# A change to a kernel

A Trainium2 kernel in Tile. Each change is traced through the code before it is run; then its result is given, and at the end why.

## The inputs

The reference program's inputs, by name, type and shape:

~~~text
L0_attn_x: float32 [2, 2048, 256]
L0_attn_W_attn: float32 [256, 768]
L0_attn_b_attn: float32 [768]
L0_attn_W_proj: float32 [256, 256]
L0_attn_b_proj: float32 [256]
L0_attn_omega: float32 [16, 128]
L0_ffn_Wg: float32 [4, 256]
L0_ffn_bg: float32 [4]
L0_ffn_Wi: float32 [1024, 256]
L0_ffn_Wo: float32 [256, 1024]
L0_ffn_A: float32 [4, 4, 256]
L0_ffn_B: float32 [4, 1024, 4]
L0_c: float32 [2, 256]
L0_wmod: float32 [256, 1536]
~~~

## The kernel

This version passes the check below.

~~~python
import math
from contextlib import ExitStack
import concourse.bass as bass
import concourse.tile as tile
from concourse import mybir
from concourse.masks import make_identity, make_lower_triangular, make_upper_triangular
from concourse._compat import with_exitstack
FP = mybir.dt.float32
AF = mybir.ActivationFunctionType
ALU = mybir.AluOpType
AX = mybir.AxisListType
P = 128
NH = 16
DH = 16
LN_EPS = 1e-5
DEN_EPS = 1e-6
def keep_written_order(tc):
    before = {}
    order = mybir.DependencyInfo(mybir.DependencyClass.NoSync, mybir.DependencyReason.DATA)
    for ins in list(tc.nc.cur_bb.bb.instructions):
        if ins.engine in before:
            tc.add_manual_dep(ins, before[ins.engine].name, order, reason="written order")
        before[ins.engine] = ins
@with_exitstack
def kernel_body(
    ctx: ExitStack,
    tc: tile.TileContext,
    x: bass.AP,
    w_attn: bass.AP,
    b_attn: bass.AP,
    w_proj: bass.AP,
    b_proj: bass.AP,
    omega: bass.AP,
    wgT: bass.AP,
    bg: bass.AP,
    wiT: bass.AP,
    woT: bass.AP,
    aT: bass.AP,
    bT: bass.AP,
    cT: bass.AP,
    wmod: bass.AP,
    out: bass.AP,
):
    nc = tc.nc
    B, T, C = x.shape
    KC = C // P
    M = omega.shape[1]
    E = wgT.shape[1]
    ER = aT.shape[1]
    R_ = ER // E
    F = wiT.shape[1]
    NF = F // P
    TB = 512
    NT = TB // P
    NBLK = T // TB
    NG = 4
    HG = NH // NG
    HW = 2 * DH
    CH = 8
    CG = P // 4
    W0, RHO = ER, ER + 1
    TH = TB // 2
    RG = 4
    assert M == P and KC == 2 and C == NH * DH and ER + 2 <= HW and RG * HW == P
    const = ctx.enter_context(tc.tile_pool(name="const", bufs=1))
    work = ctx.enter_context(tc.tile_pool(name="work", bufs=2))
    dram = ctx.enter_context(
        tc.tile_pool(name="dram", bufs=2, space=bass.MemoryType.DRAM)
    )
    psum = ctx.enter_context(tc.tile_pool(name="psum", bufs=4, space=bass.MemoryType.PSUM))
    def mm_tile(name):
        return psum.tile([P, TB], FP, tag="mm", name=name)
    def side_tile(name):
        return psum.tile([P, TB], FP, tag="side", name=name, bufs=2)
    N = B * NBLK
    st = {}
    def load(i, pieces=1):
        b, blk = divmod(i, NBLK)
        xt = work.tile([P, NT, C], FP, tag="xt", name=f"xt{i}", bufs=5)
        src = x[b, blk * TB : (blk + 1) * TB, :].rearrange("(t p) c -> p t c", p=P)
        n = NT // pieces
        for t in range(0, NT, n):
            nc.sync.dma_start(xt[:, t : t + n, :], src[:, t : t + n, :])
        st[i] = {"x": xt}
    w_sb = const.tile([P, KC, 3 * C], FP, name="w_sb")
    wi_sb = const.tile([P, KC, F], FP, name="wi_sb")
    wga_sb = const.tile([P, KC, E + ER], FP, name="wga_sb")
    bg_bc = const.tile([P, E], FP, name="bg_bc")
    bqk = const.tile([P, 4], FP, name="bqk")
    bv_bc = const.tile([P, C], FP, name="bv_bc")
    lb_sb = const.tile([P, F], FP, name="lb_sb")
    los = [const.tile([P, NT, RG, HW], FP, name=f"los{n}") for n in range(2)]
    om = const.tile([P, M], FP, name="om")
    wp_g = [const.tile([P, KC, C], FP, name=f"wp_g{b}") for b in range(B)]
    wo_g = [const.tile([P, NF, C], FP, name=f"wo_g{b}") for b in range(B)]
    bp_g = [const.tile([P, C], FP, name=f"bp_g{b}") for b in range(B)]
    modT = const.tile([P, 12, B], FP, name="modT")
    scale1 = const.tile([P, 2, KC, B], FP, name="scale1")
    ct_sb = const.tile([P, KC, B], FP, name="ct_sb")
    nc.sync.dma_start(ct_sb, cT.rearrange("(k p) b -> p k b", p=P))
    load(0, NT)
    wm = []
    for n in range(6):
        wm.append(work.tile([P, KC, C], FP, tag="g", name=f"wm{n}", bufs=NF))
    wmv = wmod.rearrange("(k p) n -> p k n", p=P)
    wav = w_attn.rearrange("(k p) n -> p k n", p=P)
    for n in (0, 1):
        nc.scalar.dma_start(wm[n], wmv[:, :, n * C : (n + 1) * C])
    cs = const.tile([P, KC, B], FP, name="cs")
    sig = const.tile([P, KC, B], FP, name="sig")
    nc.scalar.activation(sig, ct_sb, AF.Exp, scale=-1.0)
    nc.scalar.dma_start(bqk, b_attn[0 : 2 * C].rearrange("(c p) -> p c", p=P))
    for n in (1, 0):
        nc.scalar.dma_start(w_sb[:, :, n * C : (n + 1) * C], wav[:, :, n * C : (n + 1) * C])
    nc.vector.memset(om, -0.5)
    nc.vector.tensor_scalar_add(sig, sig, 1.0)
    nc.vector.reciprocal(sig, sig)
    nc.vector.tensor_mul(cs, ct_sb, sig)
    for j in range(HG):
        nc.sync.dma_start(om[2 * DH * j : 2 * DH * j + DH, :], omega)
    nc.sync.dma_start(w_sb[:, :, 2 * C : 3 * C], wav[:, :, 2 * C : 3 * C])
    nc.sync.dma_start(bv_bc, b_attn[2 * C : 3 * C].partition_broadcast(P))
    load(1)
    ident = const.tile([P, P], FP, name="ident")
    make_identity(nc, ident)
    lnm = const.tile([P, 1], FP, name="lnm")
    nc.vector.memset(lnm, -0.5 * math.log(M))
    mhalf = const.tile([P, NT], FP, name="mhalf")
    nc.vector.memset(mhalf, -0.5)
    def twice(ap):
        return ap.rearrange("p (j d) -> p j d", d=DH).unsqueeze(2).to_broadcast([P, HG, 2, DH])
    def halves(ap):
        return ap.rearrange("p (j s d) -> p j s d", s=2, d=DH)
    dup = work.tile([P, 2, P], FP, tag="rho", name="dup", bufs=1)
    for g in range(2):
        nc.gpsimd.tensor_copy(halves(dup[:, g, :]), twice(ident[:, g * P // 2 : (g + 1) * P // 2]))
    second_row = work.tile([P, P], FP, tag="kt", name="second_row")
    nc.vector.memset(halves(second_row[:])[:, :, 0, :], 0.0)
    nc.vector.memset(halves(second_row[:])[:, :, 1, :], 1.0)
    on_second = const.tile([P, 2], FP, name="on_second")
    nc.vector.tensor_mul(second_row, second_row, ident)
    nc.vector.tensor_reduce(on_second[:, 0:1], second_row, AX.X, ALU.add)
    nc.vector.tensor_scalar(on_second[:, 1:2], on_second[:, 0:1], -1.0, 1.0, ALU.mult, ALU.add)
    causal = [const.tile([P, P], FP, name=f"causal{n}") for n in range(2)]
    make_upper_triangular(nc, causal[0], val=1.0, diag=True)
    make_lower_triangular(nc, causal[1], val=1.0, diag=True)
    pa = [psum.tile([P, TB], FP, tag=f"pa{n}", name=f"pa{n}", bufs=1) for n in range(2)]
    spread = const.tile([2 * HW, P], FP, name="spread")
    tie = const.tile([P, E, E], FP, name="tie")
    csb = []
    def constants():
        for n in range(2):
            nc.vector.memset(pa[n], 0.0)
            nc.gpsimd.memset(los[n], 0.0)
        for b in range(B):
            csb.append(work.tile([P, KC, P], FP, tag="r", name=f"csb{b}"))
            nc.vector.tensor_copy(csb[b], cs[:, :, b : b + 1].to_broadcast([P, KC, P]))
        for n, w in ((0, W0), (1, RHO)):
            r0 = n * HW
            nc.vector.tensor_copy(
                spread[r0 : r0 + HW, :],
                ident[r0 : r0 + HW, r0 + w : r0 + w + 1].to_broadcast([HW, P]),
            )
        nc.vector.memset(tie, 0.0)
        for e in range(1, E):
            nc.vector.memset(tie[:, e, 0:e], 1.0)
    def load_more(s):
        if s == 0:
            for n in (3, 4, 2, 5):
                nc.sync.dma_start(wm[n], wmv[:, :, n * C : (n + 1) * C])
        elif s == 1:
            for b in range(B):
                nc.sync.dma_start(wp_g[b], w_proj.rearrange("(k p) n -> p k n", p=P))
                nc.sync.dma_start(bp_g[b], b_proj.partition_broadcast(P))
        elif s == 4:
            nc.sync.dma_start(wga_sb[:, :, 0:E], wgT.rearrange("(k p) n -> p k n", p=P))
            nc.sync.dma_start(wga_sb[:, :, E : E + ER], aT.rearrange("(k p) n -> p k n", p=P))
            nc.sync.dma_start(bg_bc, bg.partition_broadcast(P))
        elif s == 5:
            nc.sync.dma_start(wo_g[0], woT.rearrange("(k p) n -> p k n", p=P))
        elif s == 6:
            for j in range(RG):
                nc.sync.dma_start(lb_sb[HW * j : HW * j + ER, :], bT)
        elif s == 8:
            nc.sync.dma_start(wi_sb, wiT.rearrange("(k p) n -> p k n", p=P))
        elif s == 9:
            nc.sync.dma_start(wo_g[1], woT.rearrange("(k p) n -> p k n", p=P))
    def columns(which):
        pm = mm_tile(f"pm{which}")
        pmv = pm[:, 0 : 4 * B].rearrange("p (n b) -> p n b", b=B)
        for n in range(4):
            for k in range(KC):
                nc.tensor.matmul(
                    pmv[:, n, :],
                    wm[3 * which + n // 2][:, k, (n % 2) * P : (n % 2 + 1) * P],
                    cs[:, k, :],
                    start=(k == 0),
                    stop=(k == KC - 1),
                )
        nc.vector.tensor_copy(modT[:, 6 * which : 6 * which + 4, :], pmv)
        nc.vector.tensor_scalar_add(
            scale1[:, which], modT[:, 6 * which + 2 : 6 * which + 4, :], 1.0
        )
    def gate(b, gi):
        pg = mm_tile(f"pg{b}_{gi}")
        for k in range(KC):
            nc.tensor.matmul(
                pg[:, 0:C], csb[b][:, k, :], wm[2 + 3 * gi][:, k, :],
                start=(k == 0), stop=(k == KC - 1),
            )
        gt2 = work.tile([P, 2, C], FP, tag="rho", name=f"gate{b}_{gi}", bufs=1)
        sgn, row = gt2[:, 0, :], gt2[:, 1, :]
        nc.vector.tensor_scalar(sgn, pg[:, 0:C], 0.0, 2.0, ALU.is_ge, ALU.mult)
        nc.vector.tensor_scalar_add(sgn, sgn, -1.0)
        nc.vector.tensor_mul(row, pg[:, 0:C], sgn)
        nc.vector.scalar_tensor_tensor(row, row, 0.25, sgn, ALU.max, ALU.mult)
        if gi == 0:
            nc.vector.tensor_mul(
                wp_g[b], wp_g[b], row.unsqueeze(1).to_broadcast([P, KC, C])
            )
            nc.vector.tensor_mul(bp_g[b], bp_g[b], row)
        else:
            rows_g[b] = row
    rows_g = {}
    def gate_wo(b, f0, f1):
        for f in range(f0, f1, 2):
            nc.vector.tensor_mul(
                wo_g[b][:, f : f + 2, :], wo_g[b][:, f : f + 2, :],
                rows_g[b].unsqueeze(1).to_broadcast([P, 2, C]),
            )
    def ln_stats(src, nm):
        stats = work.tile([P, NT, 6], FP, tag="stats", name=f"stats{nm}")
        mv = work.tile([P, NT, 2], FP, tag="mv", name=f"mv{nm}")
        for t in range(NT):
            nc.vector.bn_stats(stats[:, t, :], src[:, t, :])
            nc.vector.bn_aggr(mv[:, t, :], stats[:, t, :])
        rstd = work.tile([P, NT], FP, tag="rstd", name=f"rstd{nm}")
        nc.vector.tensor_scalar_add(rstd, mv[:, :, 1], LN_EPS)
        nc.gpsimd.tensor_tensor(rstd, rstd, mhalf, ALU.pow)
        return mv, rstd
    def ln_apply(src, mv, rstd, nm):
        xh = work.tile([P, NT, C], FP, tag="xh", name=f"xh{nm}", bufs=1)
        for t in range(NT):
            nc.vector.tensor_scalar(
                xh[:, t, :], src[:, t, :], mv[:, t, 0:1], rstd[:, t : t + 1],
                ALU.subtract, ALU.mult,
            )
        return xh
    def to_channels(src, dst, b, which, nm):
        for k in range(KC):
            pt = (mm_tile if which else side_tile)(f"pt{nm}_{k}")
            for t in range(NT):
                nc.tensor.transpose(
                    pt[:, t * P : (t + 1) * P], src[:, t, k * P : (k + 1) * P], ident
                )
            parts = ((0, 1), (1, -1)) if which == 0 else ((None, 1),)
            for odd, step in parts:
                out, ins = (
                    ap if odd is None else
                    ap.rearrange("p (a o u) -> p a o u", o=2, u=P)[:, :, odd, :]
                    for ap in (dst[:, k, :], pt[:])
                )
                nc.vector.tensor_scalar(
                    out if step > 0 else out[:, :, ::-1], ins,
                    scale1[:, which, k, b : b + 1],
                    modT[:, 6 * which + k, b : b + 1],
                    ALU.mult, ALU.add,
                )
    def norm1_stats(i):
        st[i]["ln"] = ln_stats(st[i]["x"], f"a{i}")
    def norm1(i):
        s = st[i]
        s["xh"] = ln_apply(s["x"], *s["ln"], f"a{i}")
    def add_bias(i):
        s = st[i]
        nc.gpsimd.tensor_add(
            s["x"], s["x"], bp_g[i // NBLK][:].unsqueeze(1).to_broadcast([P, NT, C])
        )
    def channels1(i):
        s = st[i]
        s["hT"] = work.tile([P, KC, TB], FP, tag="hT", name=f"hT{i}", bufs=1)
        to_channels(s["xh"], s["hT"], i // NBLK, 0, f"a{i}")
        s["feat"], s["qd"] = {}, {}
    def query_key(i, n):
        s = st[i]
        pq = side_tile(f"pq{i}_{n}")
        for k in range(KC):
            nc.tensor.matmul(
                pq, w_sb[:, k, n * P : (n + 1) * P], s["hT"][:, k, :],
                start=(k == 0), stop=(k == KC - 1),
            )
        qs = work.tile([P, 2, TB], FP, tag="qs", name=f"qs{i}_{n}")
        nc.vector.tensor_scalar(
            qs[:, 0, :], pq, bqk[:, n : n + 1], 1.0 / math.sqrt(DH), ALU.add, ALU.mult
        )
        nc.scalar.activation(qs[:, 1, :], qs[:, 0, :], AF.Square)
        qd = dram.tile([2 * HG, 2, DH, TB], FP, tag="qd", name=f"qd{i}_{n}", bufs=4)
        nc.sync.dma_start(qd[:, 0], qs[:, 0, :])
        if i == 0:
            nc.scalar.dma_start(qd[:, 1], qs[:, 1, :])
        else:
            nc.sync.dma_start(qd[:, 1], qs[:, 1, :])
        s["qd"][n] = qd
    def bias_twice():
        pb = mm_tile("pb")
        for g in range(2):
            nc.tensor.matmul(pb[:, 4 * g : 4 * g + 4], dup[:, g, :], bqk, start=True, stop=True)
        st["bias"] = const.tile([P, 2, 4], FP, name="bias_twice")
        nc.vector.tensor_copy(st["bias"], pb[:, 0:8].rearrange("p (g n) -> p g n", n=4))
    def weights_twice(g, side, tag):
        wd = work.tile([P, KC, P], FP, tag=tag, name=f"wd{g}{side}", bufs=2 if tag == "y" else 1)
        c0 = side * C + g * P // 2
        for k in range(KC):
            nc.gpsimd.tensor_copy(halves(wd[:, k, :]), twice(w_sb[:, k, c0 : c0 + P // 2]))
        st["wd", g, side] = wd
    def features_at_once(g, side, tag):
        s = st[0]
        pq = mm_tile(f"pd{g}{side}")
        for k in range(KC):
            nc.tensor.matmul(
                pq, st["wd", g, side][:, k, :], s["hT"][:, k, :],
                start=(k == 0), stop=(k == KC - 1),
            )
        z = work.tile(
            [P, 2, TB], FP, tag=tag, name=f"z{g}{side}", bufs=2 if tag == "qs" else 1
        )
        nc.vector.tensor_scalar(
            z[:, 0, :], pq, st["bias"][:, g, 2 * side : 2 * side + 1], 1.0 / math.sqrt(DH),
            ALU.add, ALU.mult,
        )
        nc.scalar.activation(
            z[:, 1, :], z[:, 0, :], AF.Identity, scale=on_second[:, 0:1], bias=on_second[:, 1:2]
        )
        f = work.tile([P, TB], FP, tag=f"f{side}{g}", name=f"f0_{side}{g}", bufs=1)
        nc.vector.tensor_mul(f, z[:, 0, :], z[:, 1, :])
        s["feat"][side, g] = f
    def reload(i, n, hf):
        side, g = divmod(2 * n + hf, NG)
        f = work.tile([P, TB], FP, tag=f"f{side}{g}", name=f"f{i}_{side}{g}", bufs=1)
        nc.sync.dma_start(f, st[i]["qd"][n][hf * HG : (hf + 1) * HG].rearrange("j s d t -> (j s d) t"))
        st[i]["feat"][side, g] = f
    def values(i, t):
        s = st[i]
        if t == 0:
            s["v"] = work.tile([P, NT, NH, HW], FP, tag="v", name=f"v{i}")
            nc.gpsimd.memset(s["v"][:, :, :, DH:HW], 1.0)
        pv = side_tile(f"pv{i}_{t}")
        for k in range(KC):
            nc.tensor.matmul(
                pv[:, 0:C], s["hT"][:, k, t * P : (t + 1) * P], w_sb[:, k, 2 * C : 3 * C],
                start=(k == 0), stop=(k == KC - 1),
            )
        nc.vector.tensor_add(
            s["v"][:, t, :, 0:DH],
            pv[:, 0:C].rearrange("p (h d) -> p h d", d=DH),
            bv_bc[:].rearrange("p (h d) -> p h d", d=DH),
        )
    S, phi, turned, staged, y = {}, {}, {}, {}, {}
    def features(i, g, side):
        f = st[i]["feat"][side, g]
        pps = []
        for j in range(HG):
            pp = mm_tile(f"pp{i}_{g}{j}{side}")
            rs = slice(2 * DH * j, 2 * DH * (j + 1))
            nc.tensor.matmul(
                pp, om[rs, :], f[rs, :], start=True, stop=True, tile_position=(2 * DH * j, 0)
            )
            pps.append(pp)
        return i, g, side, pps
    def exponentials(i, g, side, pps):
        for j in range(HG):
            ph = work.tile(
                [P, TB], FP, tag=f"phi{side}", name=f"phi{i}_{g}{j}{side}", bufs=2 * HG
            )
            nc.scalar.activation(ph, pps[j], AF.Exp, bias=lnm)
            phi[i, g, side, j] = ph
    def carried(i, t):
        return (i % NBLK, t) != (NBLK - 1, NT - 1)
    def keys(i, g, t, tile):
        if not carried(i, t):
            return
        pk = tile(f"pk{i}_{g}{t}")
        for j in range(HG):
            nc.tensor.transpose(
                pk[:, j * P : (j + 1) * P], phi[i, g, 1, j][:, t * P : (t + 1) * P], ident
            )
        turned[i, g, t] = pk
    def keep_keys(i, g, t):
        if (i, g, t) in turned:
            kt = work.tile([P, HG, M], FP, tag="kt", name=f"kt{i}_{g}{t}")
            nc.scalar.copy(kt[:].rearrange("p h m -> p (h m)"), turned[i, g, t])
            turned[i, g, t] = kt
    def scores(*chunks):
        for j in range(HG):
            for i, g, t in sorted(chunks, key=lambda chunk: chunk[2] % 2):
                t0 = t * P
                for c in range(3, -1, -1) if t % 2 else range(4):
                    q0, q1 = (0, (c + 1) * CG) if t % 2 else (c * CG, P)
                    nc.tensor.matmul(
                        pa[t % 2][c * CG : (c + 1) * CG, j * P + q0 : j * P + q1],
                        phi[i, g, 1, j][:, t0 + c * CG : t0 + (c + 1) * CG],
                        phi[i, g, 0, j][:, t0 + q0 : t0 + q1],
                        start=True, stop=True,
                    )
    def mask(i, g, t):
        am = work.tile([P, HG, P], FP, tag="am", name=f"am{i}_{g}{t}")
        nc.vector.tensor_mul(
            am, pa[t % 2][:].rearrange("p (h q) -> p h q", h=HG),
            causal[t % 2][:].unsqueeze(1).to_broadcast([P, HG, P]),
        )
        staged[i, g, t] = am
    def outputs(i, g, ts):
        sums, ys = (side_tile(f"{nm}{i}_{g}{ts[0]}") for nm in ("ps", "py"))
        rows = [slice(j * HW, (j + 1) * HW) for j in range(HG)]
        v = st[i]["v"]
        before, added = [], []
        for t in ts:
            ps, kt = sums[:, (t % 2) * P : (t % 2 + 1) * P], turned.pop((i, g, t), None)
            before.append(None if i % NBLK == 0 and t == 0 else S[g])
            if kt is None:
                continue
            for j in range(HG):
                for c in range(4):
                    cg = slice(c * CG, (c + 1) * CG)
                    nc.tensor.matmul(
                        ps[cg, rows[j]], kt[:, j, cg], v[:, t, g * HG + j, :],
                        start=True, stop=True,
                    )
            S[g] = work.tile([P, P], FP, tag=f"S{g}", name=f"S{i}_{g}{t}", bufs=3)
            added.append((S[g], ps, before[-1]))
        for new, ps, old in added:
            if old is None:
                nc.vector.tensor_copy(new, ps)
            else:
                nc.vector.tensor_add(new, ps, old)
        if ts[0] == 0:
            y[g] = work.tile([P, TB], FP, tag="y", name=f"y{i}_{g}")
        for t, state in zip(ts, before):
            tok = slice(t * P, (t + 1) * P)
            py, am = ys[:, (t % 2) * P : (t % 2 + 1) * P], staged.pop((i, g, t))
            for j in range(HG):
                nc.tensor.matmul(
                    py[rows[j], :], v[:, t, g * HG + j, :], am[:, j, :],
                    start=True, stop=state is None,
                )
            if state is not None:
                for j in range(HG):
                    nc.tensor.matmul(
                        py[rows[j], :], state[:, rows[j]], phi[i, g, 0, j][:, tok],
                        start=False, stop=True,
                    )
        for t in ts:
            tok, py = slice(t * P, (t + 1) * P), ys[:, (t % 2) * P : (t % 2 + 1) * P]
            nc.scalar.copy(y[g][:, tok][:, ::-1] if t % 2 else y[g][:, tok], py)
        if ts[-1] == NT - 1:
            if g == 0:
                st[i]["ydr"] = dram.tile([NG, HG, 2, DH, TB], FP, tag="ydr", name=f"ydr{i}")
            nc.sync.dma_start(st[i]["ydr"][g].rearrange("j s d t -> (j s d) t"), y[g])
    def divide_load(i):
        s = st[i]
        den = work.tile([P, TB // CH], FP, tag="den", name=f"den{i}")
        nc.sync.dma_start(
            den, s["ydr"][:, :, 1, 0, :].rearrange("g j (c t) -> (g j) c t", c=CH)
        )
        num = work.tile([P, KC, TB], FP, tag="num", name=f"num{i}", bufs=1)
        for k in range(KC):
            nc.sync.dma_start(
                num[:, k, :],
                s["ydr"][2 * k : 2 * k + 2, :, 0].rearrange("g j d t -> (g j) d t"),
            )
        s["den"], s["yT"] = den, num
    def divide_invert(i):
        s = st[i]
        den = s["den"]
        nc.vector.tensor_scalar_add(den, den, DEN_EPS)
        nc.vector.reciprocal(den, den)
        rdr = dram.tile([NH, TB], FP, tag="rdr", name=f"rdr{i}")
        nc.sync.dma_start(rdr[:].rearrange("h (c t) -> (h c) t", c=CH), den)
        inv = work.tile([P, KC, TB], FP, tag="xh", name=f"inv{i}", bufs=1)
        for k in range(KC):
            nc.sync.dma_start(
                inv[:, k, :],
                rdr[k * 8 : (k + 1) * 8, :].unsqueeze(1).to_broadcast([8, DH, TB]),
            )
        s["inv"] = inv
    def divide(i):
        s = st[i]
        for k in range(KC):
            nc.vector.tensor_mul(s["yT"][:, k, :], s["yT"][:, k, :], s["inv"][:, k, :])
    def project(i, t0, t1):
        s = st[i]
        for t in range(t0, t1):
            po = side_tile(f"po{i}_{t}")
            for k in range(KC):
                nc.tensor.matmul(
                    po[:, 0:C], s["yT"][:, k, t * P : (t + 1) * P], wp_g[i // NBLK][:, k, :],
                    start=(k == 0), stop=(k == KC - 1),
                )
            nc.vector.tensor_add(s["x"][:, t, :], po[:, 0:C], s["x"][:, t, :])
    def norm2_stats(i):
        st[i]["ln"] = ln_stats(st[i]["x"], f"f{i}")
    def norm2(i):
        st[i]["xh"] = ln_apply(st[i]["x"], *st[i]["ln"], f"f{i}")
    def channels2(i):
        h2 = work.tile([P, KC, TB], FP, tag="h2", name=f"h2_{i}", bufs=1)
        to_channels(st[i]["xh"], h2, i // NBLK, 1, f"f{i}")
        st[i]["h2"] = h2
    def router(i):
        s = st[i]
        pr = side_tile(f"pr{i}")
        prv = pr[:, 0 : NT * (E + ER)].rearrange("p (t n) -> p t n", n=E + ER)
        for t in range(NT):
            for k in range(KC):
                for c in range(4):
                    t0 = t * P + c * CG
                    nc.tensor.matmul(
                        prv[c * CG : (c + 1) * CG, t, :],
                        s["h2"][:, k, t0 : t0 + CG], wga_sb[:, k, :],
                        start=(k == 0), stop=(k == KC - 1),
                    )
        lo = work.tile([P, NT, E, R_], FP, tag="lo", name=f"lo{i}")
        nc.vector.tensor_copy(
            lo[:].rearrange("p t e r -> p t (e r)"), prv[:, :, E : E + ER]
        )
        sc = work.tile([P, NT, E], FP, tag="sc", name=f"sc{i}")
        nc.vector.tensor_add(
            sc, prv[:, :, 0:E], bg_bc[:].unsqueeze(1).to_broadcast([P, NT, E])
        )
        red = work.tile([P, NT, 1], FP, tag="red", name=f"red{i}")
        nc.vector.tensor_reduce(red, sc, AX.X, ALU.max)
        nc.vector.tensor_tensor(sc, sc, red[:].to_broadcast([P, NT, E]), ALU.subtract)
        nc.scalar.activation(sc, sc, AF.Exp)
        s["lo"], s["sc"] = lo, sc
    def choose(i):
        s = st[i]
        lo, sc = s["lo"], s["sc"]
        tot = work.tile([P, NT, 1], FP, tag="tot", name=f"tot{i}")
        nc.vector.tensor_reduce(tot, sc, AX.X, ALU.add)
        nc.vector.reciprocal(tot, tot)
        nc.vector.tensor_mul(sc, sc, tot[:].to_broadcast([P, NT, E]))
        other = sc[:].unsqueeze(2).to_broadcast([P, NT, E, E])
        own = sc[:].unsqueeze(3).to_broadcast([P, NT, E, E])
        gt = work.tile([P, NT, E, E], FP, tag="gt", name=f"gt{i}")
        eq = work.tile([P, NT, E, E], FP, tag="eq", name=f"eq{i}")
        nc.vector.tensor_tensor(gt, other, own, ALU.is_gt)
        nc.vector.tensor_tensor(eq, other, own, ALU.is_equal)
        nc.vector.tensor_mul(eq, eq, tie[:].unsqueeze(1).to_broadcast([P, NT, E, E]))
        nc.vector.tensor_add(gt, gt, eq)
        rank = work.tile([P, NT, E], FP, tag="rank", name=f"rank{i}")
        nc.vector.tensor_reduce(rank, gt, AX.X, ALU.add)
        sel = work.tile([P, 2, NT, E], FP, tag="sel", name=f"sel{i}")
        for sl in range(2):
            nc.vector.scalar_tensor_tensor(
                sel[:, sl], rank, float(sl), sc, ALU.is_equal, ALU.mult
            )
        wt = work.tile([P, 2, NT, 1], FP, tag="wt", name=f"wt{i}")
        nc.vector.tensor_reduce(wt[:, :, :, 0], sel, AX.X, ALU.add)
        is2 = work.tile([P, NT, E], FP, tag="is2", name=f"is2{i}")
        nc.vector.tensor_scalar(is2, rank, 1.0, None, ALU.is_equal)
        nc.vector.tensor_mul(sel[:, 1], is2, wt[:, 0].to_broadcast([P, NT, E]))
        nc.vector.tensor_tensor(sel[:, 1], sel[:, 1], sel[:, 0], ALU.subtract)
        for n in range(2):
            nc.vector.tensor_mul(
                los[n][:, :, 0, 0:ER].rearrange("p t (e r) -> p t e r", r=R_),
                lo, sel[:, n].unsqueeze(3).to_broadcast([P, NT, E, R_]),
            )
        nc.vector.tensor_copy(los[0][:, :, 0, W0 : W0 + 1], wt[:, 0])
        inv = work.tile([P, NT, 1], FP, tag="iw", name=f"iw{i}")
        nc.vector.reciprocal(inv, wt[:, 0])
        nc.vector.tensor_mul(los[0][:, :, 0, RHO : RHO + 1], wt[:, 1], inv)
        for n in range(2):
            nc.vector.tensor_copy(
                los[n][:, :, 1:RG, 0 : RHO + 1],
                los[n][:, :, 0:1, 0 : RHO + 1].to_broadcast([P, NT, RG - 1, RHO + 1]),
            )
    def low_rank(i):
        s = st[i]
        s["lT"] = []
        for n in range(2):
            pl = mm_tile(f"pl{i}_{n}")
            for t in range(NT):
                nc.tensor.transpose(
                    pl[:, t * P : (t + 1) * P],
                    los[n][:, t].rearrange("p j r -> p (j r)"), ident,
                )
            lT = work.tile([P, TB], FP, tag=f"lT{n}", name=f"lT{i}_{n}", bufs=1)
            nc.scalar.copy(lT, pl)
            s["lT"].append(lT)
    def weigh(i):
        s = st[i]
        pw = []
        for n in range(2):
            pw.append(mm_tile(f"pw{i}_{n}"))
            rs = slice(HW * n, HW * (n + 1))
            nc.tensor.matmul(
                pw[n], spread[rs, :], s["lT"][0][rs, :],
                start=True, stop=True, tile_position=(HW * n, 0),
            )
        for k in range(KC):
            nc.vector.tensor_mul(s["h2"][:, k, :], s["h2"][:, k, :], pw[0])
        rho = work.tile([P, TB], FP, tag="rho", name=f"rho{i}", bufs=1)
        nc.scalar.copy(rho, pw[1])
        s["rho"], s["g"], s["unit"] = rho, {}, {}
    def low_step(s, n, banks, f0, ts):
        for j, ph in enumerate(banks):
            rs = slice(HW * j, HW * j + ER)
            nc.tensor.matmul(
                ph, lb_sb[rs, (f0 + j) * P : (f0 + j + 1) * P], s["lT"][n][rs, ts],
                start=False, stop=True, skip_group_check=True, tile_position=(HW * j, 0),
            )
    def hidden(i, u, banks=None):
        s = st[i]
        f0, t0 = RG * (u % 2), TH * (u // 2)
        ts = slice(t0, t0 + TH)
        banks = [b[:, 0:TH] for b in banks or [mm_tile(f"ph{i}_{u}{j}") for j in range(RG)]]
        for j, ph in enumerate(banks):
            f = f0 + j
            for k in range(KC):
                nc.tensor.matmul(
                    ph, wi_sb[:, k, f * P : (f + 1) * P], s["h2"][:, k, ts],
                    start=(k == 0), stop=False, skip_group_check=True,
                )
        s["unit"][u] = (banks, f0, ts)
    def first(i, u):
        s = st[i]
        banks, f0, ts = s["unit"][u]
        low_step(s, 0, banks, f0, ts)
        r = [
            work.tile([P, 2, TH], FP, tag="r", name=f"r{i}_{u}{n}") for n in range(2)
        ]
        for j, ph in enumerate(banks):
            nc.scalar.activation(r[j // 2][:, j % 2, :], ph, AF.Relu)
        s["unit"][u] = (banks, f0, ts, r)
    def second(i, u):
        s = st[i]
        banks, f0, ts, r = s["unit"].pop(u)
        low_step(s, 1, banks, f0, ts)
        for j, ph in enumerate(banks):
            f = f0 + j
            if f not in s["g"]:
                s["g"][f] = work.tile([P, TB], FP, tag="g", name=f"g{i}_{f}", bufs=NF)
            g = s["g"][f][:, ts]
            nc.vector.scalar_tensor_tensor(g, ph, 0.0, s["rho"][:, ts], ALU.max, ALU.mult)
            nc.gpsimd.tensor_add(g, g, r[j // 2][:, j % 2, :])
    def finish(i, t, tile=side_tile):
        s = st[i]
        po = tile(f"pf{i}_{t}")
        for f in range(NF):
            nc.tensor.matmul(
                po[:, 0:C], s["g"][f][:, t * P : (t + 1) * P], wo_g[i // NBLK][:, f, :],
                start=(f == 0), stop=(f == NF - 1),
            )
        nc.vector.tensor_add(s["x"][:, t, :], po[:, 0:C], s["x"][:, t, :])
    def store(i):
        b, blk = divmod(i, NBLK)
        nc.sync.dma_start(
            out[b, blk * TB : (blk + 1) * TB, :].rearrange("(t p) c -> p t c", p=P),
            st.pop(i)["x"],
        )
    def finish_last(i, t, f0, f1, banks={}):
        b, blk = divmod(i, NBLK)
        s = st[i]
        if f0 == 0:
            banks[t] = mm_tile(f"pf{i}_{t}")
        po = banks[t][:, 0:C]
        for f in range(f0, f1):
            nc.tensor.matmul(
                po, s["g"][f][:, t * P : (t + 1) * P], wo_g[b][:, f, :],
                start=(f == 0), stop=(f == NF - 1), skip_group_check=True,
            )
        if f1 == NF:
            nc.vector.tensor_add(s["x"][:, t, :], po, s["x"][:, t, :])
            r0 = blk * TB + t * P
            nc.sync.dma_start(out[b, r0 : r0 + P, :], s["x"][:, t, :])
    norm1_stats(0)
    columns(0)
    norm1(0)
    for g, side, tag in ((0, 1, "y"), (0, 0, "y"), (1, 1, "lT0"), (1, 0, "lT1")):
        weights_twice(g, side, tag)
    channels1(0)
    bias_twice()
    features_at_once(0, 1, "qs")
    features_at_once(0, 0, "qs")
    features_at_once(1, 1, "num")
    exponentials(*features(0, 0, 1))
    features_at_once(1, 0, "h2")
    constants()
    values(0, 0)
    exponentials(*features(0, 0, 0))
    query_key(0, 3)
    query_key(0, 1)
    for n, hf in ((3, 0), (1, 0), (3, 1), (1, 1)):
        reload(0, n, hf)
    values(0, 1)
    scores((0, 0, 0), (0, 0, 1))
    mask(0, 0, 0)
    mask(0, 0, 1)
    exponentials(*features(0, 1, 1))
    norm1_stats(1)
    PAIRS = NG * NT // 2
    def run_full(i, k, turn):
        a, p, q = i + 1, i - 1, i - 2
        late = a == N
        unit = None
        if (q >= 0 and k < 3) or (p >= 0 and k == 7):
            unit = (q, k + 1) if k < 3 else (p, 0)
        n = ({1: 2, 2: 0, 3: 3, 7: 1} if i == 0 else {0: 2, 1: 0, 2: 3, 7: 1}).get(k)
        if i == 0 and k == 0:
            values(0, 2)
            values(0, 3)
        if a < N and k == (i == 0):
            channels1(a)
        turned_here = (i, k) in ((0, 1), (1, 0), (1, 4))
        if turned_here:
            turn(mm_tile if k < 2 else side_tile)
        if p >= 0 and k == 3:
            project(p, 0, NT)
            norm2_stats(p)
        if q >= 0:
            t = ({4: 2, 5: 3} if late else {4: 0, 5: 1, 6: 2, 7: 3}).get(k)
            if t is not None:
                finish(q, t)
                if t == 3:
                    store(q)
        if p >= 0:
            if k == 4:
                channels2(p)
            elif k == 6 and q >= 0:
                low_rank(p)
        t = ({4: 0, 5: 1, 6: 2, 7: 3} if i == 0 else {0: 0, 1: 1, 2: 2, 7: 3}).get(k)
        if p >= 0 and k == 7:
            if q < 0:
                query_key(a, n)
                low_rank(p)
                values(a, t)
            weigh(p)
            if q < 0:
                turn(side_tile)
                turned_here, n, t = True, None, None
        if unit and k == 0:
            hidden(*unit)
        if a < N and n is not None:
            query_key(a, n)
        if unit and k:
            hidden(*unit)
        if unit:
            first(*unit)
        if late and k in (1, 2):
            finish(q, k - 1)
        if a < N and t is not None:
            values(a, t)
        if i == 0:
            if k in (4, 5):
                gate(k - 4, 0)
            elif k == 6:
                columns(1)
        elif i == 1 and k in (1, 4):
            gate(k // 4, 1)
        if not turned_here:
            turn(side_tile if unit else mm_tile)
        if unit:
            second(*unit)
    def amid(i, k):
        a, p = i + 1, i - 1
        if 0 <= p < N:
            if k == 0:
                divide_invert(p)
            elif k == 1:
                divide(p)
            elif k == 3:
                norm2(p)
        if a < N:
            for kk, n, hf in (
                (2, 2, 0), (2, 2, 1), (3, 0, 0), (3, 0, 1), (4, 3, 0), (4, 3, 1), (7, 1, 0), (7, 1, 1),
            ):
                if kk == k:
                    reload(a, n, hf)
        if i == 1:
            if 1 <= k <= 6:
                gate_wo((k - 1) // 3, *((0, 4), (4, 6), (6, 8))[(k - 1) % 3])
    def behind(i, k):
        a, p = i + 1, i - 1
        if 0 <= p < N and k == 5:
            choose(p)
        if i + 2 < N:
            if k == 1:
                load(i + 2)
            elif k == 5:
                norm1_stats(i + 2)
            elif k == 6:
                norm1(i + 2)
        if a < N and k == 6:
            if i == 0:
                add_bias(0)
            add_bias(a)
        if i < N and k == PAIRS - 1:
            divide_load(i)
    def chunk_at(n):
        i, n = divmod(n, NG * NT)
        return i, *divmod(n, NT)
    TOTAL = N * NG * NT
    for i in range(N):
        for k in range(PAIRS):
            n = (i * PAIRS + k) * 2
            g, t = k // 2, 2 * (k % 2)
            def turn(tile):
                for one in (t, t + 1):
                    keys(i, g, one, tile)
                for one in (t, t + 1):
                    keep_keys(i, g, one)
            run_full(i, k, turn)
            if k == 5 and i:
                router(i - 1)
            following = [chunk_at(m) for m in (n + 2, n + 3)] if n + 2 < TOTAL else []
            if following:
                scores(*following)
            outputs(i, g, (t, t + 1))
            gi, gg = divmod(n // NT + 1 + k % 2, NG)
            if gi < N:
                exponentials(*features(gi, gg, k % 2))
            for chunk in following:
                mask(*chunk)
            amid(i, k)
            if i == 0 and k == 0:
                norm1(1)
            if i == 0:
                load_more(2 * k)
                load_more(2 * k + 1)
            behind(i, k)
    p, q = N - 1, N - 2
    def other_set(name):
        return pa + [side_tile(f"{name}{n}") for n in range(2)]
    hidden(q, 1, other_set("last1"))
    first(q, 1)
    divide_invert(p)
    hidden(q, 2)
    second(q, 1)
    first(q, 2)
    hidden(q, 3, other_set("last3"))
    second(q, 2)
    first(q, 3)
    finish(q, 0, mm_tile)
    second(q, 3)
    divide(p)
    project(p, 0, NT)
    norm2_stats(p)
    norm2(p)
    finish(q, 1)
    channels2(p)
    finish(q, 2)
    router(p)
    choose(p)
    finish(q, 3)
    store(q)
    low_rank(p)
    weigh(p)
    hidden(p, 0)
    first(p, 0)
    hidden(p, 1, other_set("end1"))
    second(p, 0)
    first(p, 1)
    hidden(p, 2)
    second(p, 1)
    first(p, 2)
    hidden(p, 3, other_set("end3"))
    second(p, 2)
    first(p, 3)
    finish_last(p, 0, 0, NF)
    second(p, 3)
    finish_last(p, 1, 0, NF)
    for f0 in (0, RG):
        for t in (2, 3):
            finish_last(p, t, f0, f0 + RG)
    keep_written_order(tc)
def kernel(**inputs):
    import numpy as _np
    import concourse.bacc as _bacc
    import concourse.tile as _tile
    from concourse import mybir as _mybir
    from concourse.bass_utils import run_bass_kernel_spmd as _run
    a = {k: _np.asarray(v) for k, v in inputs.items()}
    lora_a, lora_b = a["L0_ffn_A"], a["L0_ffn_B"]
    laid = {
        "x": a["L0_attn_x"],
        "w_attn": a["L0_attn_W_attn"],
        "b_attn": a["L0_attn_b_attn"],
        "w_proj": a["L0_attn_W_proj"],
        "b_proj": a["L0_attn_b_proj"],
        "omega": a["L0_attn_omega"],
        "wgT": a["L0_ffn_Wg"].T,
        "bg": a["L0_ffn_bg"],
        "wiT": a["L0_ffn_Wi"].T,
        "woT": a["L0_ffn_Wo"].T,
        "aT": lora_a.reshape(-1, lora_a.shape[-1]).T,
        "bT": lora_b.transpose(0, 2, 1).reshape(-1, lora_b.shape[1]),
        "cT": a["L0_c"].T,
        "wmod": a["L0_wmod"],
    }
    nc = _bacc.Bacc("TRN2", target_bir_lowering=False, num_devices=1)
    arrays, args = {}, []
    for name, v in laid.items():
        v = _np.ascontiguousarray(v)
        arrays[f"in_{name}_dram"] = v
        args.append(
            nc.dram_tensor(
                f"in_{name}_dram", v.shape, _mybir.dt.from_np(v.dtype), kind="ExternalInput"
            ).ap()
        )
    shape = a["L0_attn_x"].shape
    args.append(
        nc.dram_tensor("out_0_dram", shape, _mybir.dt.float32, kind="ExternalOutput").ap()
    )
    with _tile.TileContext(nc) as tc:
        kernel_body(tc, *args)
    r = _run(nc, [arrays], core_ids=[0])
    return r.results[0]["out_0_dram"]
~~~

## The check

Each version is built for the chip and then run in the instruction-level simulator with its race detector on. The run must end, and the outputs must be finite and agree with the reference within bounds. A version can fail by a data race, a semaphore race, a deadlock, NaN or inf, wrong values, a read of memory that it has not written, or a refusal by the build. The simulator fills memory that was never written with NaN and refuses most reads of bytes that still belong to an earlier tile. Tile gives a tile its slot at its first write; tiles of one tag take their slots in the order in which the code first writes them, while other ready work may be reordered; a deadlock over slots is found when the kernel is built. The race detector takes semaphore waits and drains, with what follows from them, as order. Queue order serves between TensorE's matmuls and transposes, except in the row-tile case below; on another engine it does not order a compute instruction's write after an earlier compute instruction's read, whatever the distance. It also counts as data races, when nothing orders them, two engines on one PSUM bank and 32-partition quadrant, reads included; two matmuls from different row tiles of one tiling mode into one bank and quadrant; and two Pool instructions in which different Q7 cores both read or both write the same 16 partitions, the cores being counted from each operand's start partition. A wait on an engine's compute instruction covers its earlier compute instructions. Most reads of SBUF or PSUM bytes last written under another tensor's name are refused, padding included.

## Change 1, to the kernel above

~~~diff
--- before.py
+++ after.py
@@ -56,6 +56,7 @@
     NG = 4
     HG = NH // NG
     HW = 2 * DH
+    VW = DH + 1
     CH = 8
     CG = P // 4
     W0, RHO = ER, ER + 1
@@ -342,8 +343,8 @@
     def values(i, t):
         s = st[i]
         if t == 0:
-            s["v"] = work.tile([P, NT, NH, HW], FP, tag="v", name=f"v{i}")
-            nc.gpsimd.memset(s["v"][:, :, :, DH:HW], 1.0)
+            s["v"] = work.tile([P, NT, NH, VW], FP, tag="v", name=f"v{i}")
+            nc.gpsimd.memset(s["v"][:, :, :, DH:VW], 1.0)
         pv = side_tile(f"pv{i}_{t}")
         for k in range(KC):
             nc.tensor.matmul(
@@ -411,11 +412,13 @@
         staged[i, g, t] = am
     def outputs(i, g, ts):
         sums, ys = (side_tile(f"{nm}{i}_{g}{ts[0]}") for nm in ("ps", "py"))
-        rows = [slice(j * HW, (j + 1) * HW) for j in range(HG)]
+        rows = [slice(j * HW, j * HW + VW) for j in range(HG)]
+        cols = [slice(j * VW, (j + 1) * VW) for j in range(HG)]
         v = st[i]["v"]
         before, added = [], []
         for t in ts:
-            ps, kt = sums[:, (t % 2) * P : (t % 2 + 1) * P], turned.pop((i, g, t), None)
+            s0 = (t % 2) * P
+            ps, kt = sums[:, s0 : s0 + HG * VW], turned.pop((i, g, t), None)
             before.append(None if i % NBLK == 0 and t == 0 else S[g])
             if kt is None:
                 continue
@@ -423,10 +426,10 @@
                 for c in range(4):
                     cg = slice(c * CG, (c + 1) * CG)
                     nc.tensor.matmul(
-                        ps[cg, rows[j]], kt[:, j, cg], v[:, t, g * HG + j, :],
+                        ps[cg, cols[j]], kt[:, j, cg], v[:, t, g * HG + j, :],
                         start=True, stop=True,
                     )
-            S[g] = work.tile([P, P], FP, tag=f"S{g}", name=f"S{i}_{g}{t}", bufs=3)
+            S[g] = work.tile([P, HG * VW], FP, tag=f"S{g}", name=f"S{i}_{g}{t}", bufs=3)
             added.append((S[g], ps, before[-1]))
         for new, ps, old in added:
             if old is None:
@@ -441,13 +444,13 @@
             for j in range(HG):
                 nc.tensor.matmul(
                     py[rows[j], :], v[:, t, g * HG + j, :], am[:, j, :],
-                    start=True, stop=state is None,
+                    start=True, stop=state is None, tile_position=(0, j * HW),
                 )
             if state is not None:
                 for j in range(HG):
                     nc.tensor.matmul(
-                        py[rows[j], :], state[:, rows[j]], phi[i, g, 0, j][:, tok],
-                        start=False, stop=True,
+                        py[rows[j], :], state[:, cols[j]], phi[i, g, 0, j][:, tok],
+                        start=False, stop=True, tile_position=(0, j * HW),
                     )
         for t in ts:
             tok, py = slice(t * P, (t + 1) * P), ys[:, (t % 2) * P : (t % 2 + 1) * P]
~~~

### Trace

1. The hunks in order.
- Adds `VW = DH + 1` = 17.
- `values`: tile `v` (tag "v") shrinks from [128, 4, 16, 32] to [128, 4, 16, 17]; the Pool memset covers column 16 only.
- `outputs`: `rows[j]` becomes partitions 32j to 32j+16; new `cols[j]` is columns 17j to 17j+16; `ps` becomes 68 columns of the "side" tile `sums`, from `s0` = 0 or 128.
- State matmuls write `ps[cg, cols[j]]`; `S[g]` (tag `S{g}`, 3 slots) becomes [128, 68].
- Output matmuls write `py[rows[j], :]`, 17 partitions each, with `tile_position=(0, j * HW)`; the second set reads `state[:, cols[j]]`.
- Unchanged lines that read the result: `nc.scalar.copy(..., py)` and the DMA of `y[g]` into `ydr`.

2. Is `v` fully written? The memset writes `s["v"][:, :, :, 16:17]` for all four t, at t == 0. The `tensor_add` writes `s["v"][:, t, :, 0:DH]` for each t. Together these are columns 0 to 16, all 17. The Pool operand starts at partition 0 and spans 128, so every Q7 core keeps its own 16 partitions. The tile shrinks from 8192 to 4352 bytes per partition. Closed.

3. Do the state shapes agree? Stationary `kt[:, j, cg]` is [128, 32], moving `v[:, t, g * HG + j, :]` is [128, 17], output `ps[cg, cols[j]]` is [32, 17]. For t = 0 the four heads write columns 0-16, 17-33, 34-50, 51-67 of `sums`; for t = 1, 128 to 195. With c = 0 to 3 all 128 partitions are written. `tensor_copy(new, ps)` and `tensor_add(new, ps, old)` read exactly these 68 columns, with one PSUM input. Each matmul has `start=True, stop=True`, so none relies on another's written-bits. On the last chunk of a batch (`carried` false) `kt is None` and nothing is added. The fp32 starts, at multiples of 68 bytes, are element-aligned.

4. Is the tile position legal? Stationary `v[:, t, h, :]` is [128, 17] from partition 0, so the row position is 0. The output starts at partition 32j and the column position is `j * HW` = 0, 32, 64, 96. The Trainium skill, "TensorE: Matmul & The Clock Gate", requires the row position to match the operands' start partition and the column position to match the output's start partition; both match. All four matmuls share row tile 0 and write different quadrants, so the cross-row-tile conflict does not arise. The builder's handling of a 17-column stationary is not printed, and the verdict does not rest on it.

5. Does the accumulation into `py` still add? For ts = (0, 1) with a state, t = 0 issues four `start=True` matmuls into columns 0-127 of `ys`, then four `start=False` with stationary `state[:, cols[j]]`, [128, 17]. Only then does t = 1 start on columns 128-255. The t = 1 clear of written-bits follows t = 0's accumulation in TensorE program order and leaves data alone. The second set names the same 17 partitions and the same columns as the first. Values on the written partitions are right: rows 32j to 32j+15 hold numerators, row 32j+16 the denominator.

6. Which partitions of `ys` are written? For j = 0: 0-16; j = 1: 32-48; j = 2: 64-80; j = 3: 96-112. That is 68 partitions. Partitions 17-31, 49-63, 81-95 and 113-127, 60 in all, are named by no matmul into this tile. Before the change `rows[j]` had 32 partitions and `v` had 32 columns, so all 128 were written. The Trainium skill, "PSUM — Partial Sum Buffer", states that the inactive partitions of a written quadrant keep their old data. `constants` memsets `pa[n]`, not the "side" tiles.

7. Who reads them? The evacuation is unchanged: `py = ys[:, (t % 2) * P : (t % 2 + 1) * P]` followed by `nc.scalar.copy(y[g][:, tok]..., py)`. The partition slice is `:`, all 128. The copy therefore reads the 60 partitions of step 6 under the name `py{i}_{g}{ts[0]}`, which never wrote them.

8. What do those bytes hold on the first trip? Tag "side" has 2 slots of one bank each. In written order before the first `outputs`: `pta0_0`, `pta0_1`, `pv0_0`, `pq0_3`, `pq0_1`, `pv0_1`, then in `run_full(0, 0, ...)` `pv0_2` and `pv0_3`. `channels1(a)` waits for k == 1 when i == 0, and `turn` uses `mm_tile` since `unit` is None. Then `ps0_00` and `py0_00` are both live and take the two slots. `values` writes `pv[:, 0:C]`, columns 0-255 on all 128 partitions, and the `pt` and `pq` tiles before wrote all 512 columns. Whichever slot `py0_00` gets, columns 0-255 of partitions 17-31 were last written under an earlier tile's name. The copy for t = 0 reads columns 0-127 there. The check refuses this read of bytes last written under another tensor's name, padding included. The contents are finite leftovers of a projection; the event is the refused read, and no NaN arises first.

9. Later trips. A middle call, i = 1, g = 2, ts = (2, 3), takes a slot last used by `pq`, `pv`, `pf`, `pk` or an earlier `ps`/`py`, and has the same 60 unwritten partitions. The last call has them too. The fault is on every call and on every schedule.

10. Downstream, had the read been allowed. `ydr[g]` is laid out "(j s d)". `divide_load` reads `ydr[:, :, 1, 0, :]`, partition 32j+16, and `ydr[..., 0]`, partitions 32j to 32j+15. These all lie in `rows[j]`, so the stale rows would travel to DRAM and never reach the output. The arithmetic is sound; the fault is the wide read alone.

11. Ordering and slots. No instruction is added or removed, no tag changes its count of slots, and the PSUM tiles stay [128, 512]. The written order per engine is the same, so the slot waits have the same shape. `sums` and `ys` are separate live tiles in separate banks; VectorE reads `sums`, ScalarE reads `ys` after the TensorE writes that Tile orders it behind. SBUF use falls for `v` and for `S`, whose tile goes from 512 to 272 bytes per partition.

12. Weighing. Steps 2 to 5, 10 and 11 close: operands are legal by the stated rules, values are right, space shrinks. Steps 6 to 8 give one fault that is certain: the first `nc.scalar.copy` in `outputs(0, 0, (0, 1))` reads PSUM partitions 17-31 and their counterparts, which still hold an earlier "side" tile's data. The forecast is that the build succeeds and the simulator refuses that read.

Verdict before the run: it reads memory that it has not written, or goes out of bounds (chance of passing: 4 in 100).

### Result

The version read memory that it had not written, or went out of bounds.

~~~text
RuntimeError: Attempt to read data for psum tensor py0_00_443 (id: 32) accessed memory that's potentially conflicting with
  - pv0_3_392 (line 75, id: 28)
~~~

## Trying a fix

Steps 6 to 8 found this fault: `py0_00_443` (id 32) is the `ys` tile copied with all its partitions, and `pv0_3_392` (id 28) is the earlier tenant whose bytes remain in partitions 17-31 and their counterparts. A repair has to write those 60 partitions under the `py` name before the copy.

~~~diff
--- before.py
+++ after.py
@@ -437,4 +437,5 @@
             else:
                 nc.vector.tensor_add(new, ps, old)
+        nc.vector.memset(ys[:, 0 : 2 * P], 0.0)
         if ts[0] == 0:
             y[g] = work.tile([P, TB], FP, tag="y", name=f"y{i}_{g}")
~~~

The memset writes columns 0-255 on 128 partitions of `ys`, so the copy and the DMA of `y[g]` read only their own zeros and results. The `start=True` matmuls then overwrite their 17 rows, as `scores` does over the memset `pa`. New risk is one VectorE first write per call in a two-slot tag; `sums` is still written first, and earlier tenants are released by earlier code, so a deadlock is unlikely. A hidden second fault remains possible. Chance of passing: 90 in 100.

The patched version passed the check.

The pass confirms that `py0_00` must own what the copy reads; the patched version was not run on a chip. The patch cures that read. By step 10 no output depends on the bytes it fills, so the memset serves the check alone. It gives up nothing of the narrower `v` and `S`, but each `outputs` call gains a VectorE write that its `py` matmuls wait for. "A repair has to write those 60 partitions" is too strong: copying and storing only 17 partitions per head would avoid reading them (not run).

## Why change 1 failed

The deciding rule is the check's: most reads of SBUF or PSUM bytes last written under another tensor's name are refused, padding included. In the passing kernel the same copy was protected by the 32-column `v` and the 32-partition `rows[j]`, which wrote whole quadrants.

Only the checker objects (not run on a chip): stale rows would stay in padding that `divide_load` never reads from `ydr`.

The trace in hindsight. Step 8 left the slot open ("Whichever slot `py0_00` gets"); the message settles it as that of `pv0_3`. Step 4 left open how the builder treats a 17-column stationary; the patched version keeps it in every `py` matmul and passed. That pass also bears out the sound values of steps 5 and 10.

Step 9 guessed the middle call's slot, "last used by `pq`, `pv`, `pf`, `pk` or an earlier `ps`/`py`", and omitted `pr`. That call has k = 5, where `router(i - 1)` writes its "side" tile just before `outputs`, so `pr` is a likely last user (not run). Step 3's "multiples of 68 bytes" does not hold for t = 1, whose heads start at 512 + 68j bytes of `sums`; those starts are still element-aligned, so its conclusion stands. No second fault was named, and none showed.

To carry over. When a change narrows the partitions or columns that are written into a tile, compare the written set with the slice that every unchanged read of that tile takes. A read wider than the written set takes bytes of the slot's earlier tile or bytes never written. The check refuses most reads of an earlier tile's bytes even where nothing downstream uses them.
